# A change to a kernel

A Trainium2 kernel in raw Bass. Each change is traced through the code before it is run; then its result is given, and at the end why.

## The inputs

From the reference program:

~~~python
kernel_name = 'mk_vit_tower_d1_tok_img768_r4_52b52c'
~~~

The reference program's inputs, by name, type and shape:

~~~text
x: float32 [16, 96, 96, 3]
L0_tok_W_proj: float32 [768, 192]
L0_tok_b_proj: float32 [192]
L0_tok_pos_table: float32 [36, 192]
L0_attn_Wq: float32 [192, 384]
L0_attn_Wk: float32 [192, 384]
L0_attn_Wv: float32 [192, 192]
L0_attn_lambda_p: float32 [12, 1, 1]
L0_attn_Wo: float32 [192, 192]
L0_attn_bo: float32 [192]
L0_ffn_router_w: float32 [8, 192]
L0_ffn_probe_w: float32 [24, 192]
L0_ffn_router_emb: float32 [8, 24]
L0_ffn_fatigue: float32 [8]
L0_ffn_energy: float32 [8]
L0_ffn_w_fast1: float32 [8, 192, 768]
L0_ffn_w_slow1: float32 [8, 192, 768]
L0_ffn_h_fast1: float32 [8, 192, 768]
L0_ffn_m_gate1: float32 [8]
L0_ffn_b1: float32 [8, 768]
L0_ffn_w_fast2: float32 [8, 768, 192]
L0_ffn_w_slow2: float32 [8, 768, 192]
L0_ffn_h_fast2: float32 [8, 768, 192]
L0_ffn_m_gate2: float32 [8]
L0_ffn_b2: float32 [8, 192]
~~~

## The kernel

This version passes the check below. Parts that the changes do not touch are left out, as marked.

~~~python
from contextlib import ExitStack
import numpy as np
import concourse.bass as bass
from concourse import mybir
F32 = mybir.dt.float32
F32R = mybir.dt.float32r
F16 = mybir.dt.float16
I32 = mybir.dt.int32
U32 = mybir.dt.uint32
ALU = mybir.AluOpType
ACT = mybir.ActivationFunctionType
AX = mybir.AxisListType.X
IMAGES, SIDE, CH, PATCH = 16, 96, 3, 16
GRID = SIDE // PATCH
KEYS = GRID * GRID
TOK = IMAGES * KEYS
C = 192
KP = C // 2
PK = PATCH * PATCH * CH // 128
GROUPS = 2
GI = IMAGES // GROUPS
GT = TOK // GROUPS
TT = 96
NT = TOK // TT
TG = NT // GROUPS
HEADS, D = 12, 16
TRI = 3
ROWS = TRI * KEYS
NTRI = HEADS // TRI
QC = 4
E, HID = 8, 768
HC = HID // 128
CAP = 256
ST = CAP // 128
ROUNDS = -(-TOK // CAP)
XROW = C + 4
DR = 24
EPS = 1e-5
BEYOND = 4096.0
FALLBACK_LINKS = 12
SBANK = (4, 0)
QKBANK = (2, 3, 0, 1)
RANKBANK = (3, 1)
# ... lines 44 to 52 left out
SMALL = _next
def build(nc, patches, pos, wqk, wvo, small, w1, w2, wsmall, out):
    ctx = ExitStack()
    with ctx:
        def sb(name, shape, dt=F32):
            return ctx.enter_context(nc.sbuf_tensor(name, shape, dt))
        def sem(name):
            return ctx.enter_context(nc.semaphore(name))
        psum = ctx.enter_context(nc.psum_tensor("psum", [128, 8, 512], F32))
        bank = [psum[:, i, :] for i in range(8)]
        v_dram = nc.dram_tensor("v_rows", [2, TOK, C], F32, kind="Internal").ap()
        xs_dram = nc.dram_tensor("slot_rows", [E * CAP, XROW], F32, kind="Internal").ap()
        acc_dram = nc.dram_tensor("sum_rows", [TOK + CAP, C], F32, kind="Internal").ap()
# ... lines 66 to 73 left out
        PW = TOK + C
# ... lines 75 to 78 left out
        QKN = 2 * 2 * QC * 128
        VON = 2 * 2 * C
# ... lines 81 to 85 left out
        def small_of(name, rows=128):
            a, b = _cols[name]
            return sm[0:rows, a:b]
# ... lines 89 to 101 left out
        xT = sb("xT", [KP, 2, 2, GT], F32R)
        qb = sb("qb", [128, 2, QC, GI, 128], F16)
        kT = sb("kT", [128, 2, QC, GT], F16)
        vrow = sb("vrow", [TT, TG, 2, C])
        vb = sb("vb", [128, GROUPS * GI * 2 * 2 * TRI * D])
        vbd = vb[0:2 * KEYS, :].rearrange("p (g b a j n) -> p g b a j n", g=GROUPS, b=GI, a=2, j=TRI)
        ex = sb("ex", [ROWS, 3, 2 * NTRI, KEYS])
        dif = sb("dif", [ROWS, 4, NTRI, KEYS])
# ... lines 110 to 201 left out
        def at(eng, s, value):
            if not isinstance(value, int) or value > 0:
                eng.wait_ge(s, value)
# ... lines 205 to 207 left out
        def group(i):
            return i // TG, i % TG
# ... lines 210 to 214 left out
        def outputs(u):
            first = 2 * u * KEYS - u // (GI // 2) * GT
            src = bank[7][0:KP, 0:4 * KEYS].rearrange("p (b k n) -> p k b n", b=2, k=2)
            return src, [oT[:, s, :, first:first + 2 * KEYS].rearrange("p k (b n) -> p k b n", b=2)
                         for s in range(2)]
        def gain_w(n, part):
            return wsm[0:(KP if part == 0 else 128), n % E, HC + 2 + part:HC + 3 + part]
        def rounds_of(eng):
            eng.wait_ge(rounds_done, 1)
            return eng.value_load(rounds_i[0:1, 0:1], min_val=1, max_val=ROUNDS)
# ... lines 225 to 232 left out
        def _(sp):
# ... lines 234 to 238 left out
            def load1(r, e):
                at(sp, w_lo[0], E * r + e - 1)
                if isinstance(r, int) and r == 0 and e == 1:
                    sp.wait_ge(pw_lo, PK)
                sp.dma_start(stage1[0:KP, e % 2], w1[e]).then_inc(st1_in[e % 2], 16)
            def load2(r, e):
                at(sp, w_lo[1], E * r + e - 1)
                if isinstance(r, int) and r == 0 and e == 1:
                    sp.wait_ge(qk_lo0, 1)
                    sp.wait_ge(vo_lo, 1)
# ... lines 249 to 263 left out
            def fallback(r):
                for e in range(E):
                    load1(r, e)
                    load2(r, e)
# ... lines 268 to 272 left out
        def _(pe):
            mm = nc.tensor.matmul
            def three(out_, a, b, start, stop):
                mm(out_, a[0], b[0], start=start, stop=False)
                mm(out_, a[0], b[1], start=False, stop=False)
                return mm(out_, a[1], b[0], start=False, stop=stop)
# ... lines 279 to 286 left out
            for k in range(PK):
                pe.wait_ge(pw_lo, k + 1)
                for i in range(NT):
# ... lines 290 to 292 left out
                    if k == PK - 1:
                        last.then_inc(emb_ready, 1)
            def xT_tile(i):
                g, t = group(i)
                pe.wait_ge(xn_done, i + 1)
                at(pe, xT_lo, i - 1)
                if i == 0:
                    pe.wait_ge(rmat_done, 1)
                for k in range(2):
                    last = nc.tensor.transpose(bank[6 + i % 2][0:KP, k * TT:(k + 1) * TT],
                                               xnr[:, t, k * KP:(k + 1) * KP], ident[0:TT, 0:TT])
                last.then_inc(xT_ready, 1)
            def qk(g, chunks):
                pe.wait_ge(xT_lo, TG * (g + 1))
                pe.wait_ge(qk_lo0, 1)
                for m in chunks:
                    n = 2 * QC * g + m
                    if m >= 4:
                        pe.wait_ge(qk_lo, n - 3)
                    elif g and m < 2:
                        pe.wait_ge(v_taken, NT)
                    elif g:
                        pe.wait_ge(s_taken, GI)
                    else:
                        pe.wait_ge(emb_taken, QKBANK[m] + 1)
                    for k in range(2):
                        last = three(bank[QKBANK[n % 4]][:, 0:GT], [w[:, k, m % 2, m // 2, :] for w in wq],
                                     [xT[:, s, k, :] for s in range(2)], k == 0, k == 1)
                    last.then_inc(qk_ready, 1)
            def v(g):
                pe.wait_ge(vo_lo, 1)
                pe.wait_ge(xT_lo, TG * (g + 1))
                for t in range(TG):
                    i = TG * g + t
                    if i < 2:
                        pe.wait_ge(qk_lo, 2 * QC - 3 + i)
                    else:
                        pe.wait_ge(v_taken, i - 1)
                    for k in range(2):
                        last = three(bank[2 + i % 2][0:TT, 0:C],
                                     [xT[:, s, k, t * TT:(t + 1) * TT] for s in range(2)],
                                     [w[:, k, 0, :] for w in wv], k == 0, k == 1)
                    last.then_inc(v_ready, 1)
            def scores(b):
                g, bi = b // GI, b % GI
                at(pe, s_taken, b - 1)
                if b < 2:
                    pe.wait_ge(emb_taken, NT)
                if bi == 0:
                    pe.wait_ge(qk_lo, 2 * QC * (g + 1))
                for c in range(QC):
                    for t in range(2):
                        rows = slice(64 * t, 64 * t + 64)
                        o = psum[:, SBANK[b % 2] + t, c * KEYS:(c + 1) * KEYS]
                        last = three(o, [qb[rows, s, c, bi, :] for s in range(2)],
                                     [kT[rows, s, c, bi * KEYS:(bi + 1) * KEYS] for s in range(2)],
                                     True, True)
                last.then_inc(s_ready, 1)
            def dT_pair(u):
                pe.wait_ge(dif_done, 2 * u + 2)
                at(pe, dT_taken, u)
                if u == 0:
                    pe.wait_ge(xT_lo, NT)
                for m in range(4):
                    b = 2 * u + m // 2
                    last = nc.tensor.transpose(
                        bank[6][0:2 * KEYS, m * ROWS:(m + 1) * ROWS],
                        dif[:, b % 4, 2 * (m % 2):2 * (m % 2) + 2, :].rearrange("p j n -> p (j n)"),
                        identR)
                last.then_inc(dT_ready, 1)
            def pv_pair(u):
                g = u // (GI // 2)
                pe.wait_ge(dT_taken, u + 1)
                pe.wait_ge(v_in[g], 32)
                at(pe, oT_done, u)
                if u == 0:
                    pe.wait_ge(xT_lo, NT)
                for m in range(4):
                    bi = (2 * u + m // 2) % GI
                    for j in range(TRI):
                        last = mm(bank[7][2 * D * j:2 * D * (j + 1), m * KEYS:(m + 1) * KEYS],
                                  vbd[:, g, bi, m % 2, j, :],
                                  dT[:, u % 2, m, j * KEYS:(j + 1) * KEYS], start=True, stop=True)
                last.then_inc(pv_ready, 1)
            def wo(g):
                pe.wait_ge(oT_done, GI // 2 * (g + 1))
                pe.wait_ge(v_taken, NT)
                for t in range(TG):
                    i = TG * g + t
                    at(pe, h2_done, i - 1)
                    at(pe, rt_taken, g)
                    at(pe, rank_taken, g)
                    for k in range(2):
                        last = three(bank[2 + i % 2][0:TT, 0:C],
                                     [oT[:, s, k, t * TT:(t + 1) * TT] for s in range(2)],
                                     [w[:, k, 1, :] for w in wv], k == 0, k == 1)
                    last.then_inc(wo_ready, 1)
            def router(g):
                pe.wait_ge(h2_done, TG * (g + 1))
                at(pe, rank_taken, g)
                for t in range(TG + 1):
                    if t < TG:
                        i = TG * g + t
                        pe.wait_ge(x2_done, i + 1)
                        at(pe, x2T_taken, i)
                        for k in range(2):
                            last = nc.tensor.transpose(bank[3][0:KP, k * TT:(k + 1) * TT],
                                                       xrow[:, i, k * KP:(k + 1) * KP],
                                                       ident[0:TT, 0:TT])
                        last.then_inc(x2T_ready, 1)
                    if t > 0:
                        i = TG * g + t - 1
                        pe.wait_ge(x2T_taken, i + 1)
                        for k in range(2):
                            last = mm(bank[2][0:TT, (t - 1) * (2 * E + DR):t * (2 * E + DR)],
                                      x2T[:, i % 2, k, :], rmat[:, k, :], start=(k == 0), stop=(k == 1))
                        last.then_inc(rt_ready, 1)
            def ranks(g):
                pe.wait_ge(consts16, 2)
                pe.wait_ge(hots_done, g + 1)
                if g:
                    pe.wait_ge(s_taken, IMAGES)
                else:
                    pe.wait_ge(x2T_taken, TG)
                rb = bank[RANKBANK[g]]
                o = rb[0:TT, g * TG * E:(g + 1) * TG * E]
                mm(o, before16[:, :], hots[:, TG * g:TG * (g + 1), :].rearrange("p t e -> p (t e)"),
                   start=True, stop=False, skip_group_check=True)
                for j in range(TG * (g + 1) - 1):
                    first = max(j + 1, TG * g)
                    last = mm(rb[0:TT, first * E:(g + 1) * TG * E], ones16[:, 0:TT],
                              bc(hots[:, j, :], 1, TG * (g + 1) - first), start=False,
                              stop=(j == TG * (g + 1) - 2), skip_group_check=True)
                last.then_inc(rank_ready, 1)
            def counts():
                pe.wait_ge(oT_done, IMAGES // 2)
                for i in range(NT):
                    last = mm(bank[7][:, 0:E], ones16[:, :], hots[:, i, :], start=(i == 0), stop=(i == NT - 1))
                last.then_inc(count_ready, 1)
            for i in range(TG):
                xT_tile(i)
            qk(0, range(2 * QC))
            v(0)
            for i in range(TG, NT):
                xT_tile(i)
            v(1)
            for b in range(IMAGES):
                if b == GI - 1:
                    qk(1, range(0, 2))
                scores(b)
                if b >= 3 and b % 2:
                    dT_pair((b - 3) // 2)
                if b >= 4 and b % 2 == 0:
                    pv_pair((b - 4) // 2)
                if b == GI - 1:
                    qk(1, range(2, 2 * QC))
                if b == GI + 3:
                    wo(0)
                if b == GI + 5:
                    router(0)
                if b == IMAGES - 1:
                    ranks(0)
            pv_pair(IMAGES // 2 - 2)
            dT_pair(IMAGES // 2 - 1)
            pv_pair(IMAGES // 2 - 1)
            wo(1)
            router(1)
            ranks(1)
            counts()
            def slot_rows(r, e):
                pe.wait_ge(xs_in[e // 2], (r + 1) * 16)
                at(pe, xg_lo, E * r + e)
                if e == 0:
                    pe.wait_ge(s_taken, IMAGES)
                for k in range(2):
                    for s in range(ST):
                        last = nc.tensor.transpose(
                            bank[0][0:KP, k * CAP + s * 128:k * CAP + (s + 1) * 128],
                            xs[:, e * ST + s, k * KP:(k + 1) * KP], ident[:, :])
                last.then_inc(xg_ready, 1)
            def layer1(r, e, p):
                n = E * r + e
                if p == 0:
                    pe.wait_ge(xg_lo, n + 1)
                    pe.wait_ge(w_lo[0], n + 1)
                at(pe, relu_done, 3 * (n - 1) + p + 1)
                if isinstance(r, int) and n == 0:
                    pe.wait_ge(*((rank_taken, GROUPS), (rt_taken, GROUPS), (x2T_taken, NT))[p])
                for q in range(2):
                    for k in range(2):
                        last = three(bank[1 + p][:, q * CAP:(q + 1) * CAP],
                                     [w[e % 2][:, k, (2 * p + q) * 128:(2 * p + q + 1) * 128]
                                      for w in (w1h, w1l)],
                                     [xg[e % 2][:, s, k, :] for s in range(2)], k == 0, k == 1)
                last.then_inc(l1_ready, 1)
            def layer2(r, e, p):
                n = E * r + e
                pe.wait_ge(h_lo, 3 * n + p + 1)
                if p == 0:
                    pe.wait_ge(w_lo[1], n + 1)
                    at(pe, yT_done, n)
                    if isinstance(r, int) and n == 0:
                        pe.wait_ge(s_taken, IMAGES)
                for q in range(2):
                    for m in range(2):
                        c = 2 * p + q
                        last = three(bank[4 + m][0:KP, 0:CAP],
                                     [w[e % 2][:, c, m * KP:(m + 1) * KP] for w in (w2h, w2l)],
                                     [a[e % 2][:, c, :] for a in (hh, hl)], c == 0, c == HC - 1)
                if p == 2:
                    last.then_inc(y_ready, 1)
            def back(r, e):
                n = E * r + e
                pe.wait_ge(yT_done, n + 1)
                at(pe, yg_done, n)
                if isinstance(r, int) and n == 0:
                    pe.wait_ge(dT_taken, IMAGES // 2)
                for s in range(ST):
                    for m in range(2):
# ... lines 512 to 541 left out
        def _(act):
# ... lines 543 to 552 left out
            nc.scalar.activation(lam[:, :], small_of("lam", ROWS), ACT.Exp).then_inc(lam_done, 1)
            def xT_high(i):
                g, t = group(i)
                act.wait_ge(xT_ready, i + 1)
                if i == TG:
                    act.wait_ge(v_ready, TG)
                nc.scalar.activation(xT[:, 0, :, t * TT:(t + 1) * TT],
                                     bank[6 + i % 2][0:KP, 0:2 * TT].rearrange("p (k n) -> p k n", k=2),
                                     ACT.Copy).then_inc(xT_hi, 1)
            def qk_high(g):
                if g:
                    act.wait_ge(s_ready, GI * g)
                else:
                    act.wait_ge(q_zeroed, 1)
                for m in range(2 * QC):
                    n, c = 2 * QC * g + m, m // 2
                    act.wait_ge(qk_ready, n + 1)
                    src = bank[QKBANK[n % 4]][:, 0:GT]
                    if m % 2:
                        nc.scalar.activation(kT[:, 0, c, :], src, ACT.Copy).then_inc(qk_hi, 1)
                    else:
                        src = src.rearrange("p (b n) -> p b n", b=GI)
                        for j in range(TRI):
                            last = nc.scalar.activation(
                                qb[:, 0, c, :, j * KEYS:(j + 1) * KEYS], src, ACT.Copy,
                                scale=qmask[:, j:j + 1])
                        last.then_inc(qk_hi, 1)
            def v_rows(g):
                for t in range(TG):
                    i = TG * g + t
                    act.wait_ge(v_ready, i + 1)
                    if g:
                        act.wait_ge(v_out[0], 32)
                    if i == 0:
                        act.wait_ge(v_zeroed, 1)
                    for s in range(2):
                        last = nc.scalar.activation(
                            vrow[:, t, s, :].rearrange("p (m t n) -> p m t n", t=2, n=D)[:, :, s, :],
                            bank[2 + i % 2][0:TT, s * KP:(s + 1) * KP].rearrange("p (m n) -> p m n", n=D),
                            ACT.Copy)
                    last.then_inc(v_taken, 1)
                act.wait_ge(v_taken, TG * (g + 1))
                for s in range(2):
                    act.dma_start(v_dram[s, g * GT:(g + 1) * GT, :].rearrange("(t p) c -> p t c", p=TT),
                                  vrow[:, :, s, :]).then_inc(v_out[g], 16)
            def v_blocks(g):
                act.wait_ge(v_out[g], 32)
                for s in range(2):
                    act.dma_start(vbd[s * KEYS:(s + 1) * KEYS, g].rearrange("p b a j n -> p b (a j n)"),
                                  v_dram[s, g * GT:(g + 1) * GT, :].rearrange("(b p) n -> p b n", p=KEYS)) \
                       .then_inc(v_in[g], 16)
            def exps(b):
                act.wait_ge(s_taken, b + 1)
                nc.scalar.activation(ex[:, b % 3], ex[:, b % 3], ACT.Exp).then_inc(exp_done, 1)
            def dT_copy(u):
                act.wait_ge(dT_ready, u + 1)
                at(act, pv_ready, u - 1)
                nc.scalar.activation(dT[:, u % 2],
                                     bank[6][0:2 * KEYS, 0:4 * ROWS].rearrange("p (m n) -> p m n", m=4),
                                     ACT.Copy).then_inc(dT_taken, 1)
            def output_high(u):
                act.wait_ge(pv_ready, u + 1)
                if u == GI // 2:
                    act.wait_ge(wo_ready, TG)
                src, halves = outputs(u)
                nc.scalar.activation(halves[0], src, ACT.Copy).then_inc(oT_hi, 1)
            def x2T_copy(i):
                act.wait_ge(x2T_ready, i + 1)
                at(act, rt_ready, i - 1)
                nc.scalar.activation(x2T[:, i % 2],
                                     bank[3][0:KP, 0:2 * TT].rearrange("p (k n) -> p k n", k=2),
                                     ACT.Copy).then_inc(x2T_taken, 1)
            def gap_exp(g):
                act.wait_ge(gap_done, g + 1)
                nc.scalar.activation(gt[:, 1, :], gt[:, 0, :], ACT.Exp).then_inc(gexp_done, 1)
            def w_high(r, e, part):
                n = E * r + e
                act.wait_ge(w_sum[part], n + 1)
                if isinstance(r, int) and n < 2:
                    act.wait_ge(emb_ready, NT)
                if part == 0:
                    at(act, l1_ready, 3 * (n - 1))
                    src = stage1[0:KP, e % 2, 0, :]
                    dst = w1h[e % 2].rearrange("p k n -> p (k n)")
                else:
                    at(act, y_ready, n - 1)
                    src = stage2[:, e % 2, 0, :]
                    dst = w2h[e % 2].rearrange("p k n -> p (k n)")
                nc.scalar.activation(dst, src, ACT.Copy).then_inc(w_hi[part], 1)
            for i in range(TG):
                xT_high(i)
            qk_high(0)
            v_rows(0)
            for i in range(TG, NT):
                xT_high(i)
            v_rows(1)
            for b in range(IMAGES):
                exps(b)
                if b == 1:
                    v_blocks(0)
                if b == 3:
                    v_blocks(1)
                if b >= 3 and b % 2:
                    dT_copy((b - 3) // 2)
                if b >= 4 and b % 2 == 0:
                    output_high((b - 4) // 2)
                if b == GI - 1:
                    qk_high(1)
                if b == GI + 5:
                    for i in range(TG):
                        x2T_copy(i)
                if b == 2:
                    w_high(0, 0, 0)
                    w_high(0, 0, 1)
                if b == IMAGES - 1:
                    gap_exp(0)
            output_high(IMAGES // 2 - 2)
            dT_copy(IMAGES // 2 - 1)
            output_high(IMAGES // 2 - 1)
            w_high(0, 1, 0)
            for i in range(TG, NT):
                x2T_copy(i)
            w_high(0, 1, 1)
            gap_exp(1)
            def sum_init(g):
                act.wait_ge(h2_done, TG * (g + 1))
                act.dma_start(acc_dram[g * GT:(g + 1) * GT, :].rearrange("(t p) c -> p t c", p=TT),
                              h[:, TG * g:TG * (g + 1), :]).then_inc(acc_init, 16)
            def load_slots(r):
                act.wait_ge(scattered, (r + 1) * (2 * NT * 16))
                if isinstance(r, int):
                    act.wait_ge(s_ready, IMAGES)
                for j in range(4):
                    act.dma_start(xs[:, 4 * j:4 * j + 4, :],
                                  xs_dram.rearrange("(n p) c -> p n c", p=128)[:, 4 * j:4 * j + 4, :]) \
                       .then_inc(xs_in[j], 16)
            def slot_high(r, e):
                n = E * r + e
                act.wait_ge(xg_ready, n + 1)
                at(act, l1_ready, 3 * (n - 1))
                nc.scalar.activation(xg[e % 2][:, 0], bank[0][0:KP, :].rearrange("p (k n) -> p k n", k=2),
                                     ACT.Copy).then_inc(xg_hi, 1)
            def hidden(r, e, p):
                n = E * r + e
                j = 3 * n + p
                slot = (3 * e + p) % 2
                act.wait_ge(l1_ready, j + 1)
                at(act, sq_done, j - 1)
                if isinstance(r, int) and j == 0:
                    act.wait_ge(wsmall_in, 16)
                for q in range(2):
                    last = nc.scalar.activation(
                        relu[slot][:, q * CAP:(q + 1) * CAP], bank[1 + p][:, q * CAP:(q + 1) * CAP],
                        ACT.Relu, bias=wsm[:, e, 2 * p + q:2 * p + q + 1])
                last.then_inc(relu_done, 1)
                act.wait_ge(relu_done, j + 1)
                at(act, h_lo, j - 1)
                nc.scalar.activation(hsq[slot], relu[slot], ACT.Square).then_inc(sq_done, 1)
            def y_bias(r, e):
                n = E * r + e
                act.wait_ge(y_ready, n + 1)
                at(act, yb_ready, n)
                for m in range(2):
                    last = nc.scalar.activation(yT[:, m, :], bank[4 + m][0:KP, 0:CAP], ACT.Identity,
                                                bias=wsm[0:KP, e, HC + m:HC + m + 1])
# ... lines 718 to 722 left out
            for s in range(E + 1):
# ... lines 724 to 727 left out
                if s + 1 < E:
                    slot_high(0, s + 1)
                    if s >= 1:
                        w_high(0, s + 1, 0)
                if s < E:
                    hidden(0, s, 1)
                    if s >= 2:
                        w_high(0, s, 1)
                    hidden(0, s, 2)
            y_bias(0, E - 1)
            def fallback(r):
                act.wait_ge(yg_done, E * r)
                load_slots(r)
                for e in range(E):
                    w_high(r, e, 0)
                    w_high(r, e, 1)
                    slot_high(r, e)
                    for p in range(3):
# ... lines 746 to 749 left out
        def _(dve):
            vec = nc.vector
            links = [0]
            def link(ins, r=0):
                links[0] += 1
                ins.then_inc(dve_self, 1)
                dve.wait_ge(dve_self, links[0] + (0 if isinstance(r, int) else (r - 1) * FALLBACK_LINKS))
            dve.wait_ge(small_in, 16)
            vec.tensor_copy(before16[:, :], small_of("before", TT)).then_inc(consts16, 1)
# ... lines 759 to 771 left out
            def low(dst, src, hi):
                return vec.tensor_tensor(dst, src, hi.bitcast(F32), ALU.subtract)
# ... lines 774 to 789 left out
            def row_stats(ln, i, bnk, done):
                vec.tensor_tensor(h[:, i, :], bnk[0:TT, 0:C], h[:, i, :], ALU.add).then_inc(done, 1)
            def stats1(ln, i):
                vec.bn_stats(stats[:, ln, i, :], h[:, i, :]).then_inc(dve_self, 1)
                links[0] += 1
            def stats2(ln, i):
                vec.bn_aggr(mv[:, ln, i, :], stats[:, ln, i, :]).then_inc(mv_done, 1)
            def normalise(dst, ln, i):
                return vec.tensor_scalar(dst, h[:, i, :], mv[:, ln, i, 0:1], rstd[:, ln, i:i + 1],
                                         ALU.subtract, ALU.mult)
# ... lines 800 to 812 left out
            def ln1(g):
# ... lines 814 to 816 left out
                for t in range(TG):
                    normalise(xnr[:, t, :], 0, TG * g + t).then_inc(xn_done, 1)
            def xT_low(i):
                g, t = group(i)
                dve.wait_ge(xT_hi, i + 1)
                vec.tensor_tensor(xT[:, 1, :, t * TT:(t + 1) * TT],
                                  bank[6 + i % 2][0:KP, 0:2 * TT].rearrange("p (k n) -> p k n", k=2),
                                  xT[:, 0, :, t * TT:(t + 1) * TT].bitcast(F32), ALU.subtract) \
                    .then_inc(xT_lo, 1)
            def qk_low(g):
                for m in range(2 * QC):
                    n, c = 2 * QC * g + m, m // 2
                    dve.wait_ge(qk_hi, n + 1)
                    src = bank[QKBANK[n % 4]][:, 0:GT]
                    if m % 2:
                        vec.tensor_tensor(kT[:, 1, c, :], src, kT[:, 0, c, :], ALU.subtract) \
                            .then_inc(qk_lo, 1)
                    else:
                        src = src.rearrange("p (b n) -> p b n", b=GI)
                        for j in range(TRI):
                            cols = slice(j * KEYS, (j + 1) * KEYS)
                            last = vec.scalar_tensor_tensor(
                                qb[:, 1, c, :, cols], src, qmask[:, j:j + 1], qb[:, 0, c, :, cols],
                                ALU.mult, ALU.subtract)
                        last.then_inc(qk_lo, 1)
            def softmax_top(b):
                s = psum[0:ROWS, SBANK[b % 2]:SBANK[b % 2] + 2, 0:QC * KEYS] \
                    .rearrange("p t (c n) -> p c t n", c=QC)
                dve.wait_ge(s_ready, b + 1)
                vec.reduce_max(mx[:, b % 2, :].rearrange("p (c t) -> p c t", t=2), s, AX).then_inc(mx_done, 1)
                if b >= 1 and b != GI:
                    softmax_sum(b - 1)
                dve.wait_ge(mx_done, b + 1)
                at(dve, dif_done, b - 2)
                vec.tensor_tensor(ex[:, b % 3].rearrange("p (c t) n -> p c t n", t=2), s,
                                  bc(mx[:, b % 2, :].rearrange("p (c t) -> p c t", t=2), 3, KEYS),
                                  ALU.subtract) \
                    .then_inc(s_taken, 1)
                if b >= 1 and b != GI:
                    softmax_scale(b - 1)
            def softmax_sum(b):
                dve.wait_ge(exp_done, b + 1)
                vec.reduce_sum(den[:, b % 2, :], ex[:, b % 3], AX).then_inc(den_done, 1)
            def softmax_scale(b):
                dve.wait_ge(den_done, b + 1)
                at(dve, dif_done, b - 2)
                vec.reciprocal(rec[:, b % 3, :], den[:, b % 2, :]).then_inc(rec_done, 1)
            def output_low(u):
                dve.wait_ge(oT_hi, u + 1)
                src, halves = outputs(u)
                vec.tensor_tensor(halves[1], src, halves[0].bitcast(F32), ALU.subtract).then_inc(oT_done, 1)
            def residual(g):
                if g == 0:
                    dve.wait_ge(h_biased, 1)
                for i in range(TG * g, TG * g + TG):
                    dve.wait_ge(wo_ready, i + 1)
                    row_stats(1, i, bank[2 + i % 2], h2_done)
                dve.wait_ge(h2_done, TG * (g + 1))
                for i in range(TG * g, TG * g + TG):
                    stats1(1, i)
                dve.wait_ge(dve_self, links[0])
                for i in range(TG * g, TG * g + TG):
                    stats2(1, i)
            def ln2(g):
                dve.wait_ge(rstd_done, GROUPS + g + 1)
                for i in range(TG * g, TG * g + TG):
                    normalise(xrow[:, i, 0:C], 1, i).then_inc(x2_done, 1)
            def route_probe(g):
                dve.wait_ge(rt_ready, TG * (g + 1))
                vec.tensor_copy(rsc[:, :, :], bank[2][0:TT, 0:TG * (2 * E + DR)]
                                .rearrange("p (t n) -> p t n", t=TG)).then_inc(rt_taken, 1)
                dve.wait_ge(rt_taken, g + 1)
                link(vec.tensor_tensor(usq[:, :, :], rsc[:, :, 2 * E:], rsc[:, :, 2 * E:], ALU.mult))
                link(vec.reduce_sum(un[:, 0, :], usq[:, :, :], AX))
                vec.tensor_scalar(un[:, 1, :], un[:, 0, :], 1e-24, None, ALU.max).then_inc(un_clamped, 1)
            def route_choose(g):
                dve.wait_ge(un_pow, g + 1)
                link(vec.tensor_tensor(logit[:, :, :], rsc[:, :, E:2 * E], bc(un[:, 0, :], 2, E), ALU.mult))
                link(vec.tensor_tensor(logit[:, :, :], logit[:, :, :], rsc[:, :, 0:E], ALU.add))
                link(vec.tensor_tensor(logit[:, :, :], logit[:, :, :], bc(lconst[:, :], 1, TG), ALU.add))
                for t in range(TG):
                    vec.max(top[:, t, :], logit[:, t, :]).then_inc(dve_self, 1)
                links[0] += TG
                dve.wait_ge(dve_self, links[0])
                vec.tensor_tensor(gt[:, 0, :], top[:, :, 1], top[:, :, 0], ALU.subtract).then_inc(gap_done, 1)
                for t in range(TG):
                    vec.max_index(topi[:, t, :], top[:, t, :], logit[:, t, :]).then_inc(dve_self, 1)
                links[0] += TG
                dve.wait_ge(dve_self, links[0])
                tiles = slice(TG * g, TG * (g + 1))
                link(vec.tensor_copy(topf[:, tiles, :], topi[:, :, 0:2]))
                link(vec.tensor_tensor(
                    hot[:, :, :], bc(small_of("iota", TT), 1, 2 * TG),
                    bc(topf[:, tiles, :].rearrange("p t k -> p (t k)"), 2, E), ALU.is_equal))
                two = hot[:, :, :].rearrange("p (t k) e -> p t k e", k=2)
                vec.tensor_tensor(hots[:, tiles, :], two[:, :, 0, :], two[:, :, 1, :], ALU.add) \
                    .then_inc(hots_done, 1)
                link(vec.tensor_scalar(base[:, tiles, :], topf[:, tiles, :], float(CAP), None, ALU.mult))
                dve.wait_ge(gexp_done, g + 1)
                link(vec.tensor_scalar(gt[:, 2, :], gt[:, 1, :], 1.0, None, ALU.add))
                link(vec.reciprocal(gt[:, 3, :], gt[:, 2, :]))
                link(vec.tensor_tensor(xrow[:, tiles, C + 1], gt[:, 1, :], gt[:, 3, :], ALU.mult))
                vec.tensor_copy(xrow[:, tiles, C + 3], topf[:, tiles, 0])
                vec.tensor_tensor(xrow[:, tiles, C + 2], gt[:, 3, :], xrow[:, tiles, C + 1], ALU.subtract) \
                    .then_inc(row_done, 1)
            def route_rank(g):
                tiles = slice(TG * g, TG * (g + 1))
                dve.wait_ge(rank_ready, g + 1)
                src = bank[RANKBANK[g]][0:TT, g * TG * E:(g + 1) * TG * E].rearrange("p (t e) -> p t e", t=TG)
                vec.tensor_tensor(rk[:, :, :, :], hot[:, :, :].rearrange("p (t k) e -> p t k e", k=2),
                                  bc(src, 2, 2), ALU.mult).then_inc(rank_taken, 1)
                dve.wait_ge(rank_taken, g + 1)
                link(vec.reduce_sum(rank[:, tiles, :], rk[:, :, :, :], AX))
                place_rows(tiles, 0)
            def place_rows(tiles, r):
                a, b = rank[:, tiles, :], base[:, tiles, :]
                link(vec.tensor_scalar(live[:, 0, tiles, :], a, 0.0, None, ALU.is_ge), r)
                link(vec.scalar_tensor_tensor(live[:, 1, tiles, :], a, float(CAP), live[:, 0, tiles, :],
                                              ALU.is_lt, ALU.mult), r)
                link(vec.scalar_tensor_tensor(place[:, tiles, :], a, -BEYOND, b, ALU.add, ALU.add), r)
                link(vec.tensor_tensor(place[:, tiles, :], place[:, tiles, :], live[:, 1, tiles, :],
                                       ALU.mult), r)
                vec.tensor_scalar(idx[:, tiles, :], place[:, tiles, :], BEYOND, None, ALU.add) \
                    .then_inc(idx_done, 1)
            def count_rounds():
                dve.wait_ge(count_ready, 1)
                vec.tensor_copy(cnt[:, :], bank[7][:, 0:E]).then_inc(count_taken, 1)
                dve.wait_ge(count_taken, 1)
                link(vec.reduce_max(rounds_f[:, 0:1], cnt[:, :], AX))
                link(vec.tensor_scalar(rounds_f[:, 1:2], rounds_f[:, 0:1], float(CAP), 1.0,
                                       ALU.is_gt, ALU.add))
                for k in range(2, ROUNDS):
                    link(vec.tensor_scalar(rounds_f[:, 2:3], rounds_f[:, 0:1], float(k * CAP), None,
                                           ALU.is_gt))
                    link(vec.tensor_tensor(rounds_f[:, 1:2], rounds_f[:, 1:2], rounds_f[:, 2:3], ALU.add))
                vec.tensor_copy(rounds_i[:, :], rounds_f[:, 1:2]).then_inc(rounds_done, 1)
# ... lines 953 to 966 left out
            def staged(e, part, row):
                return stage1[0:KP, e % 2, row, :] if part == 0 else stage2[:, e % 2, row, :]
            def w_total(r, e, part):
                dve.wait_ge(w_added[part], E * r + e + 1)
                if isinstance(r, int) and e == 0:
                    dve.wait_ge(wsmall_in, 16)
                vec.scalar_tensor_tensor(staged(e, part, 0), staged(e, part, 0), gain_w(e, part),
                                         staged(e, part, 1), ALU.mult, ALU.add).then_inc(w_sum[part], 1)
            def w_low(r, e, part):
                dve.wait_ge(w_hi[part], E * r + e + 1)
                hi, lo = ((w1h, w1l), (w2h, w2l))[part]
                flat = "p k n -> p (k n)"
                low(lo[e % 2].rearrange(flat), staged(e, part, 0), hi[e % 2].rearrange(flat)) \
                    .then_inc(w_lo[part], 1)
            def slot_low(r, e):
                dve.wait_ge(xg_hi, E * r + e + 1)
                low(xg[e % 2][:, 1], bank[0][0:KP, :].rearrange("p (k n) -> p k n", k=2),
                    xg[e % 2][:, 0]).then_inc(xg_lo, 1)
            def hidden_halves(r, e, p):
                n = E * r + e
                j = 3 * n + p
                src = hsq[(3 * e + p) % 2].rearrange("p (q n) -> p q n", q=2)
                cs = slice(2 * p, 2 * p + 2)
                dve.wait_ge(sq_done, j + 1)
                at(dve, y_ready, n - 1)
                vec.tensor_copy(hh[e % 2][:, cs, :], src).then_inc(h_hi, 1)
                dve.wait_ge(h_hi, j + 1)
                low(hl[e % 2][:, cs, :], src, hh[e % 2][:, cs, :]).then_inc(h_lo, 1)
            def gated(r, e):
                n = E * r + e
                dve.wait_ge(yb_ready, n + 1)
                dve.wait_ge(sidx_done, r + 1)
                at(dve, added, (n - 1) * ST * 16)
                for s in range(ST):
                    last = vec.tensor_scalar(yg[e % 2][:, s, :], bank[6][:, s * C:(s + 1) * C],
                                             sgate[:, e * ST + s:e * ST + s + 1], None, ALU.mult)
                last.then_inc(yg_done, 1)
            dve.wait_ge(pos_biased, 1)
            embedded(0)
            embedded(1)
            ln1(0)
            embedded_stats(1)
            for i in range(TG):
                xT_low(i)
            ln1(1)
            qk_low(0)
            w_total(0, 0, 0)
            w_total(0, 0, 1)
            for i in range(TG, NT):
                xT_low(i)
            for b in range(IMAGES):
                softmax_top(b)
                if b >= 4 and b % 2 == 0:
                    output_low((b - 4) // 2)
                if b == GI - 1:
                    w_low(0, 0, 0)
                    w_low(0, 0, 1)
                    softmax_sum(b)
                    softmax_scale(b)
                    qk_low(1)
                if b == GI + 3:
                    residual(0)
                if b == GI + 4:
                    ln2(0)
                if b == GI + 6:
                    route_probe(0)
                if b == IMAGES - 1:
                    route_choose(0)
            softmax_sum(IMAGES - 1)
            softmax_scale(IMAGES - 1)
            output_low(IMAGES // 2 - 2)
            route_rank(0)
            output_low(IMAGES // 2 - 1)
            w_total(0, 1, 0)
            residual(1)
            w_total(0, 1, 1)
            ln2(1)
            w_low(0, 1, 0)
            route_probe(1)
            route_choose(1)
            route_rank(1)
            count_rounds()
            w_low(0, 1, 1)
            slot_low(0, 0)
            for s in range(E + 1):
                if 1 <= s and s + 1 < E:
                    w_total(0, s + 1, 0)
                if s < E:
                    hidden_halves(0, s, 0)
                if s == 0:
                    slots(0)
                if s >= 2:
                    gated(0, s - 2)
                if s + 1 < E:
                    slot_low(0, s + 1)
                if 2 <= s < E:
                    w_total(0, s, 1)
                if 1 <= s and s + 1 < E:
                    w_low(0, s + 1, 0)
                if s < E:
                    hidden_halves(0, s, 1)
                if 2 <= s < E:
                    w_low(0, s, 1)
                if s < E:
                    hidden_halves(0, s, 2)
            gated(0, E - 1)
            before = links[0]
            def fallback(r):
                dve.wait_ge(scattered, r * (2 * NT * 16))
                link(vec.tensor_scalar(rank[:, :, :], rank[:, :, :], -float(CAP), None, ALU.add), r)
                place_rows(slice(0, NT), r)
                dve.wait_ge(added, r * (E * ST * 16))
                link(vec.tensor_scalar(cnt[:, :], cnt[:, :], -float(CAP), None, ALU.add), r)
                slots(r)
                for e in range(E):
                    w_total(r, e, 0)
                    w_total(r, e, 1)
                    w_low(r, e, 0)
                    w_low(r, e, 1)
                    slot_low(r, e)
                    for p in range(3):
                        hidden_halves(r, e, p)
                    gated(r, e)
                assert links[0] - before == FALLBACK_LINKS
            more_rounds(dve, fallback)
        @block.gpsimd
        def _(pool):
            gp = nc.gpsimd
            links = [0]
            def link(ins):
                links[0] += 1
                ins.then_inc(pool_self, 1)
                pool.wait_ge(pool_self, links[0])
# ... lines 1100 to 1111 left out
            def hold(k):
                gp.tensor_tensor(held[:, k:k + 1], zero[0:1, 0:1], zero[0:1, 1:2], ALU.add)
            def inverse_std(ln, g):
                tiles = slice(TG * g, TG * (g + 1))
                pool.wait_ge(mv_done, (ln * GROUPS + g + 1) * TG)
                link(gp.tensor_scalar(rstd[:, ln, tiles], mv[:, ln, tiles, 1], EPS, 1.0, ALU.add, ALU.mult))
                gp.tensor_tensor(rstd[:, ln, tiles], rstd[:, ln, tiles], nhalf[0:TT, 0:TG], ALU.pow) \
                    .then_inc(rstd_done, 1)
            def difference(b):
                pool.wait_ge(rec_done, b + 1)
                if b == 0:
                    pool.wait_ge(lam_done, 1)
                link(gp.tensor_tensor(rec[:, b % 3, NTRI:], rec[:, b % 3, NTRI:], lam[:, :], ALU.mult))
                link(gp.tensor_tensor(ex[:, b % 3], ex[:, b % 3], bc(rec[:, b % 3, :], 2, KEYS), ALU.mult))
                at(pool, dT_ready, (b - 4) // 2 + 1 if b >= 4 else 0)
                gp.tensor_tensor(dif[:, b % 4], ex[:, b % 3, 0:NTRI], ex[:, b % 3, NTRI:], ALU.subtract) \
                    .then_inc(dif_done, 1)
            def w_add(r, e, part):
                s = (st1_in, st2_in)[part][e % 2]
                pool.wait_ge(s, (E // 2 * r + e // 2 + 1) * 16)
                a = stage1[0:KP, e % 2] if part == 0 else stage2[:, e % 2]
                gp.tensor_tensor(a[:, 1, :], a[:, 1, :], a[:, 2, :], ALU.add).then_inc(w_added[part], 1)
            def probe_norm(g):
                pool.wait_ge(un_clamped, g + 1)
                gp.tensor_tensor(un[:, 0, :], un[:, 1, :], nhalf[0:TT, 0:TG], ALU.pow).then_inc(un_pow, 1)
            def scatter(i, k):
                pool.indirect_dma_start(
                    xs_dram, bass.IndirectOffsetOnAxis(ap=idx[:, i, k:k + 1], axis=0), xrow[:, i, :], None,
                    bounds_check=E * CAP - 1, oob_is_err=False).then_inc(scattered, 16)
            def add_rows(r, e):
                n = E * r + e
                pool.wait_ge(yg_done, n + 1)
                at(pool, added, n * ST * 16)
                pool.wait_ge(acc_init, GROUPS * 16)
                if not isinstance(r, int):
                    hold(e)
                for s in range(ST):
                    j = e * ST + s
                    pool.indirect_dma_start(
                        acc_dram, bass.IndirectOffsetOnAxis(ap=sidx[:, j:j + 1], axis=0),
                        yg[e % 2][:, s, :], None, compute_op=ALU.add).then_inc(added, 16)
            def scatter_rows(g):
                pool.wait_ge(idx_done, g + 1)
                pool.wait_ge(row_done, g + 1)
                for i in range(TG * g, TG * (g + 1)):
                    for k in range(2):
                        scatter(i, k)
            inverse_std(0, 0)
            w_add(0, 0, 0)
            inverse_std(0, 1)
            w_add(0, 0, 1)
            pool.dma_start(xs_dram.rearrange("(n p) c -> p n c", p=128), bc(zero[:, :], 1, E * ST)) \
                .then_inc(zero_out, 16)
            pool.dma_start(acc_dram[TOK:, :].rearrange("(n p) c -> p n c", p=128),
                           bc(zero[:, 0:C], 1, ST)).then_inc(zero_out, 16)
            w_add(0, 1, 0)
            w_add(0, 1, 1)
            pool.wait_ge(xn_done, NT)
            gp.tensor_tensor(h[:, :, :], h[:, :, :], bc(small_of("bo", TT), 1, NT), ALU.add) \
                .then_inc(h_biased, 1)
            for b in range(IMAGES):
                difference(b)
                if b == GI + 2:
                    inverse_std(1, 0)
                if b == GI + 6:
                    probe_norm(0)
            pool.wait_ge(zero_out, 32)
            scatter_rows(0)
            inverse_std(1, 1)
            w_add(0, 2, 0)
            probe_norm(1)
            w_add(0, 2, 1)
            scatter_rows(1)
            for part in range(2):
                w_add(0, 3, part)
            for s in range(E + 2):
                if 4 <= s + 2 < E:
                    w_add(0, s + 2, 0)
                if s >= 2:
                    add_rows(0, s - 2)
                if 4 <= s + 1 < E:
                    w_add(0, s + 1, 1)
            def fallback(r):
                pool.wait_ge(idx_done, GROUPS + r)
                for j in range(4):
                    pool.wait_ge(xs_in[j], r * 16)
                hold(E)
                for i in range(NT):
                    for k in range(2):
                        scatter(i, k)
                for e in range(E):
                    w_add(r, e, 0)
                    w_add(r, e, 1)
                    add_rows(r, e)
            more_rounds(pool, fallback)
_INPUTS = ("patches", "pos", "wqk", "wvo", "small", "w1", "w2", "wsmall")
def kernel(**inputs):
    import concourse.bacc as bacc
    from concourse.bass_utils import run_bass_kernel_spmd as run
    a = {k: np.asarray(v) for k, v in inputs.items()}
    f = "L0_ffn_"
    x = a["x"].reshape(IMAGES, GRID, PATCH, GRID, PATCH, CH).transpose(2, 4, 5, 0, 1, 3)
    chunks = lambda m, n: m.reshape(n, m.shape[0] // n, *m.shape[1:]).swapaxes(0, 1)
    arrays = {}
    arrays["patches"] = np.concatenate([chunks(x.reshape(PATCH * PATCH * CH, TOK), PK),
                                        chunks(a["L0_tok_W_proj"], PK)], axis=2)
    arrays["pos"] = chunks(np.tile(a["L0_tok_pos_table"], (IMAGES, 1)), NT)
    wqk = np.zeros((KP, 2, 2, QC, 128), np.float32)
    for j, name in enumerate(("L0_attn_Wq", "L0_attn_Wk")):
        w = chunks(a[name], 2).reshape(KP, 2, QC, 2, TRI * D)
        for t in range(2):
            wqk[:, :, j, :, 64 * t:64 * t + TRI * D] = w[:, :, :, t, :]
    arrays["wqk"] = wqk.reshape(KP, -1)
    wo = chunks(a["L0_attn_Wo"], 2).reshape(2, TRI, D, 2, C).swapaxes(0, 1).reshape(KP, 2, C)
    wvc = a["L0_attn_Wv"].reshape(C, 2, 2, TRI * D).swapaxes(1, 2).reshape(C, C)
    arrays["wvo"] = np.stack([chunks(wvc, 2), wo], 2).reshape(KP, -1)
    arrays["w1"] = np.stack([a[f + n].reshape(E, 2, KP, HID).swapaxes(1, 2).reshape(E, KP, W1N)
                             for n in ("w_slow1", "w_fast1", "h_fast1")], 2)
# ... lines 1230 to 1238 left out
    def put(name, value):
        lo, hi = _cols[name]
        s[0:value.shape[0], lo:hi] = value.reshape(value.shape[0], -1)
# ... lines 1242 to 1247 left out
    put("energy", np.tile(a[f + "energy"], (128, 1)))
    put("fatigue", np.tile(a[f + "fatigue"], (128, 1)))
    put("iota", np.tile(np.arange(E, dtype=np.float32), (128, 1)))
# ... lines 1251 to 1253 left out
    put("expert", np.tile((n // ST).astype(np.float32), (128, 1)))
    put("bo", np.tile(a["L0_attn_bo"], (128, 1)))
    put("bp", np.tile(a["L0_tok_b_proj"], (128, 1)))
# ... lines 1257 to 1263 left out
    ins = [nc.dram_tensor(k, v.shape, mybir.dt.from_np(v.dtype), kind="ExternalInput").ap()
           for k, v in arrays.items()]
    out = nc.dram_tensor("out_rows", (TOK, C), F32, kind="ExternalOutput").ap()
    build(nc, *ins, out)
    r = run(nc, [arrays], core_ids=[0])
    return r.results[0]["out_rows"].reshape(IMAGES, KEYS, C)
~~~

## The check

Each version is built for the chip and then run in the instruction-level simulator with its race detector on. The run must end, and the outputs must be finite and agree with the reference within bounds. A version can fail by a data race, a semaphore race, a deadlock, NaN or inf, wrong values, a read of memory that it has not written, or a refusal by the build. The simulator fills memory that was never written with NaN and refuses most reads of bytes that still belong to an earlier tile.

## Change 1, to the kernel above

~~~diff
--- before.py
+++ after.py
@@ -433,27 +433,27 @@
                 xT_tile(i)
             qk(0, range(2 * QC))
             v(0)
-            for i in range(TG, NT):
-                xT_tile(i)
-            v(1)
             for b in range(IMAGES):
                 if b == GI - 1:
                     qk(1, range(0, 2))
                 scores(b)
-                if b >= 3 and b % 2:
-                    dT_pair((b - 3) // 2)
+                if b < TG:
+                    xT_tile(TG + b)
+                if b == TG:
+                    v(1)
+                if b >= 5 and b % 2:
+                    pv_pair((b - 5) // 2)
                 if b >= 4 and b % 2 == 0:
-                    pv_pair((b - 4) // 2)
+                    dT_pair((b - 4) // 2)
                 if b == GI - 1:
                     qk(1, range(2, 2 * QC))
-                if b == GI + 3:
+                if b == GI + 4:
                     wo(0)
-                if b == GI + 5:
-                    router(0)
-                if b == IMAGES - 1:
-                    ranks(0)
+            dT_pair(IMAGES // 2 - 2)
+            router(0)
             pv_pair(IMAGES // 2 - 2)
             dT_pair(IMAGES // 2 - 1)
+            ranks(0)
             pv_pair(IMAGES // 2 - 1)
             wo(1)
             router(1)
@@ -643,32 +643,31 @@
                 xT_high(i)
             qk_high(0)
             v_rows(0)
-            for i in range(TG, NT):
-                xT_high(i)
-            v_rows(1)
             for b in range(IMAGES):
+                if b < TG:
+                    xT_high(TG + b)
                 exps(b)
                 if b == 1:
                     v_blocks(0)
-                if b == 3:
+                if b == TG:
+                    v_rows(1)
+                if b == TG + 2:
                     v_blocks(1)
-                if b >= 3 and b % 2:
-                    dT_copy((b - 3) // 2)
                 if b >= 4 and b % 2 == 0:
-                    output_high((b - 4) // 2)
+                    dT_copy((b - 4) // 2)
+                if b >= 5 and b % 2:
+                    output_high((b - 5) // 2)
                 if b == GI - 1:
                     qk_high(1)
-                if b == GI + 5:
-                    for i in range(TG):
-                        x2T_copy(i)
-                if b == 2:
-                    w_high(0, 0, 0)
-                    w_high(0, 0, 1)
-                if b == IMAGES - 1:
-                    gap_exp(0)
+            dT_copy(IMAGES // 2 - 2)
+            for i in range(TG):
+                x2T_copy(i)
             output_high(IMAGES // 2 - 2)
+            w_high(0, 0, 0)
             dT_copy(IMAGES // 2 - 1)
+            gap_exp(0)
             output_high(IMAGES // 2 - 1)
+            w_high(0, 0, 1)
             w_high(0, 1, 0)
             for i in range(TG, NT):
                 x2T_copy(i)
@@ -1012,40 +1011,39 @@
             qk_low(0)
             w_total(0, 0, 0)
             w_total(0, 0, 1)
-            for i in range(TG, NT):
-                xT_low(i)
             for b in range(IMAGES):
                 softmax_top(b)
-                if b >= 4 and b % 2 == 0:
-                    output_low((b - 4) // 2)
+                if b < TG:
+                    xT_low(TG + b)
+                if b >= 6 and b % 2 == 0:
+                    output_low((b - 6) // 2)
                 if b == GI - 1:
-                    w_low(0, 0, 0)
-                    w_low(0, 0, 1)
                     softmax_sum(b)
                     softmax_scale(b)
                     qk_low(1)
-                if b == GI + 3:
+                if b == GI + 5:
                     residual(0)
-                if b == GI + 4:
+                if b == GI + 6:
                     ln2(0)
-                if b == GI + 6:
-                    route_probe(0)
-                if b == IMAGES - 1:
-                    route_choose(0)
             softmax_sum(IMAGES - 1)
             softmax_scale(IMAGES - 1)
+            output_low(IMAGES // 2 - 3)
+            route_probe(0)
+            route_choose(0)
             output_low(IMAGES // 2 - 2)
             route_rank(0)
             output_low(IMAGES // 2 - 1)
+            w_low(0, 0, 0)
+            residual(1)
             w_total(0, 1, 0)
-            residual(1)
+            ln2(1)
+            w_low(0, 0, 1)
             w_total(0, 1, 1)
-            ln2(1)
-            w_low(0, 1, 0)
             route_probe(1)
             route_choose(1)
             route_rank(1)
             count_rounds()
+            w_low(0, 1, 0)
             w_low(0, 1, 1)
             slot_low(0, 0)
             for s in range(E + 1):
@@ -1171,10 +1169,9 @@
                 .then_inc(h_biased, 1)
             for b in range(IMAGES):
                 difference(b)
-                if b == GI + 2:
+                if b == GI + 4:
                     inverse_std(1, 0)
-                if b == GI + 6:
-                    probe_norm(0)
+            probe_norm(0)
             pool.wait_ge(zero_out, 32)
             scatter_rows(0)
             inverse_std(1, 1)
~~~

### Trace

1. The diff in order, with KEYS=36, IMAGES=16, GI=8, NT=6, TG=3.
 - PE: `xT_tile(3..5)` moves inside b=0..2 (banks 6/7, `xT_ready`). `v(1)` goes to b=3 (banks 2/3, `v_ready`). `dT_pair` goes to even b≥4 (bank 6) and `pv_pair` to odd b≥5 (bank 7). `wo(0)` goes from b=11 to b=12. `router(0)` and `ranks(0)` move after the loop.
 - ACT: `xT_high(3..5)`, `v_rows(1)`, `v_blocks(1)`, `dT_copy`, `output_high`, `x2T_copy`, `w_high(0,0,*)` and `gap_exp(0)` move.
 - DVE: `xT_low(3..5)` goes to b=0..2, and `output_low` to (b-6)//2 on even b≥6. `residual(0)` goes from b=11 to b=13 and `ln2(0)` from b=12 to b=14. `route_probe(0)`, `route_choose(0)` and `w_low(0,0,*)` go after the loop.
 - Pool: `inverse_std(1,0)` goes from b=10 to b=12, and `probe_norm(0)` after the loop.

2. Transposes inside the loop. Could `xT_tile(3)` overwrite a bank still being read? It writes bank 7, last used by tile 1, behind `at(pe, xT_lo, i - 1)` = 2, so `xT_low(1)` has finished. Tile 4 waits 3 (bank 6, tile 2 read), and tile 5 waits 4 (bank 7, tile 3 read). On the SBUF side, `xT_high(3)` replaces columns of `xT` that group 0 used; `act.wait_ge(v_ready, TG)` at `i == TG` holds it until v(0) is complete, and qk(0) precedes v(0) in PE order, in which matmuls complete. `xnr` was written by `ln1(1)`, whose first lines are left out; the `xn_done` wait of i+1 orders the transpose's read.

3. Can these moved steps block each other? PE issues scores(0), then tile 3. ACT at b=0 takes `xT_high(3)`, then exps(0). DVE runs softmax_top(0), needing `s_ready` 1, then `xT_low(3)`. At PE b=2, tile 5 needs `xT_lo` 4, which DVE delivers at b=0. v(1) at b=3 needs `xT_lo` 6, delivered by DVE b=2, which needs only scores(2). Its i=5 needs `v_taken` 4, from ACT's `v_rows(1)` at b=3 after exps(3); exps(3) needs softmax_top(3), and scores(3) precedes v(1). No cycle appears here.

4. `v_rows(1)` rewrites `vrow` after `act.wait_ge(v_out[0], 32)`, so group 0's stores have landed. `v_blocks(1)` at b=5 waits `v_out[1]` 32, and its reader `pv_pair(4)` waits `v_in[1]` 32.

5. dT and pv pairs. dT_pair(0) at b=4 waits `dif_done` 2 and `xT_lo` 6, so bank 6 is free of xT readers. dT_copy(0) runs at ACT b=4. pv_pair(0) at b=5 waits `dT_ready` 1 through the name `dT_taken`, that is, the copy itself. output_high(0) is at ACT b=5 and output_low(0) at DVE b=6. pv_pair(1) at b=7 waits `oT_done` 1, met at DVE b=6, whose scores(6) are already issued. dT_pair(1) at b=6 waits `dT_taken` 1. The wording in this step about `dT_ready` is corrected here: the wait is on `dT_taken`, incremented by `dT_copy`. In a middle trip, pv_pair(3) at b=11 waits `oT_done` 3, and output_low(2) runs at DVE b=10.

6. Does the ring of four `dif` slots stall? `difference(4)` waits `dT_ready` 1, given by dT_pair(0) at PE b=4, which needs `dif_done` 2 only. softmax_top(7) needs `dif_done` 5, reachable then. The mid-loop qk(1) chunks 0 and 1 wait `v_taken` 6, met after ACT b=3; chunks 2 and 3 wait `s_taken` 8, and softmax_top(7) follows scores(7), issued before them. This part stays live.

7. wo(0). PE at b=12 runs scores(12), dT_pair(4), then wo(0). Its first wait is `pe.wait_ge(oT_done, GI // 2 * (g + 1))` = 4. output_low(3) runs at DVE b=12 ((12-6)//2=3), after softmax_top(12), which needs `s_ready` 13; scores(12) gives it. output_high(3) runs at ACT b=11 after pv_pair(3). The wait is met.

8. Inside wo(0), `at(pe, h2_done, i - 1)` gives -1 for i=0 and 0 for i=1, both skipped. For i=2 the value is 1, and `at` emits `eng.wait_ge(h2_done, 1)`. Who increments `h2_done`? The printed writer is `residual`, through `row_stats(1, i, bank[2 + i % 2], h2_done)`. `residual(0)` now runs in DVE's loop under `if b == GI + 5`, that is b=13, after `softmax_top(13)`.

9. Is softmax_top(13) reachable while PE sits in wo(0)? It begins with `dve.wait_ge(s_ready, b + 1)` = 14. `s_ready` rises once per `scores` call, so scores(0..12) leave it at 13. scores(13) belongs to PE trip b=13, behind wo(0) in the same stream. PE waits for `h2_done` 1; DVE waits for `s_ready` 14. Could PE run scores(13) ahead? The Trainium skill's TensorE page limits its reordering to pulling LDWEIGHTS ahead; MATMULs stay in program order, so `s_ready` cannot reach 14.

10. Was the pairing different before? Earlier wo(0) followed scores(11) on PE, and residual(0) followed softmax_top(11) on DVE, so `s_ready` 12 was available. The two moves are by one and by two trips, which opens the one-trip gap. DVE's b=12 body (softmax_top, output_low(3)) has nothing else that raises `h2_done`.

11. Remaining places, briefly. `inverse_std(1,0)` at Pool b=12 waits `mv_done` 9, which needs residual(0); it joins the stall behind the same cycle. The tail order (router(0), ranks(0), `w_low(0,0,*)`) lies past the stop. The SP stream is partly left out, as are `fallback`, `slots`, `back` and `more_rounds`; none is a printed source of `h2_done`.

12. Weighing: the accesses before b=12 are ordered by the waits traced in steps 2 to 6, and no race was found there. The PE and DVE cycle at wo(0), tile 2, holds on every schedule, since both waits sit in fixed program order. The forecast is a hang: PE stuck on `h2_done` ≥ 1, DVE on `s_ready` ≥ 14, ACT and Pool starved after them.

Verdict before the run: it deadlocks (chance of passing: 2 in 100).

### Result

The version deadlocked.

~~~text
DeadlockException: Deadlock detected!
simulate(): machine quiescent with 45 timeline(s) still parked — deadlock:
  core 0 I-2950: parked on SemWait { wait: SyncWait { sync_type: semaphore, id: 160, ant_name: Some("s_taken"), wait_mode: sem_ge_imm, wait_value: Some(14), wait_reg: None }, receive_overhead_ns: 8 }
  core 0 I-3950: parked on SemWait { wait: SyncWait { sync_type: semaphore, id: 159, ant_name: Some("s_ready"), wait_mode: sem_ge_imm, wait_value: Some(14), wait_reg: None }, receive_overhead_ns: 7 }
  core 0 I-4955: parked on SemWait { wait: SyncWait { sync_type: semaphore, id: 164, ant_name: Some("rec_done"), wait_mode: sem_ge_imm, wait_value: Some(13), wait_reg: None }, receive_overhead_ns: 35 }
  core 0 I-69: parked on SemWait { wait: SyncWait { sync_type: semaphore, id: 197, ant_name: Some("w1_lo"), wait_mode: sem_ge_imm, wait_value: Some(1), wait_reg: None }, receive_overhead_ns: 0 }
  core 0 I-908: parked on SemWait { wait: SyncWait { sync_type: semaphore, id: 172, ant_name: Some("h2_done"), wait_mode: sem_ge_imm, wait_value: Some(1), wait_reg: None }, receive_overhead_ns: 29 }
[cut]
~~~

## Trying a fix

Steps 8 and 9 found it: `h2_done` 1 parks PE in `wo(0)`, `s_ready` 14 parks DVE in `softmax_top(13)`; `s_taken` 14 and `rec_done` 13 follow. `residual(0)` belongs at DVE trip 12, behind `output_low(3)`; this keeps the changed place of `wo(0)`. The message is cut.

~~~diff
--- before.py
+++ after.py
@@ -1022,5 +1022,5 @@
                     softmax_scale(b)
                     qk_low(1)
-                if b == GI + 5:
+                if b == GI + 4:
                     residual(0)
                 if b == GI + 6:
~~~

At trip 12 `softmax_top(12)` needs only `s_ready` 13, and `output_low(3)` gives `wo(0)` its `oT_done` 4; `residual(0)` then raises `h2_done` without `scores(13)`. Pool's `inverse_std(1, 0)` follows `difference(12)`, fed by `softmax_top(13)`, so `ln2(0)` at trip 14 is served. The tail's waits, recounted, form no cycle. The remaining risk is a hidden fault: storage shared through left-out lines, or the left-out SP order against the later `w_low(0, 0, 0)`. Chance of passing: 82 in 100.

The patched version passed the check.

The run confirms that the cycle is gone in the simulator; the patched version was not run on a chip. The patch cures the fault and gives up one of the two trips by which `residual(0)` was moved: it now precedes `softmax_top(13)`. Moving `wo(0)` to `b == GI + 5` is another place to mend by the printed waits; it was not run. "needs only `s_ready` 13" is false: `softmax_top(12)` also waits `dif_done` 10, `exp_done` 12, `den_done` 12 and `mx_done` 13.

## Why change 1 failed

The rule is that a wait in an in-order stream may not need, directly or through other engines, an increment that is reached only after work that stands later in the same stream; here that work is `scores(13)`, one trip later. It comes from the code's waits and each stream's order. Before the change the block and its consumer shared a trip, whose scores had already been issued. A chip would hang too, since the waits are real semaphores (not run).

The trace in hindsight. The trace's forecast was right. Steps 8 and 9 decided it, and step 10's pairing holds.

Step 5 is false in first writing, "waits `dT_ready` 1 through the name `dT_taken`": the code has `pe.wait_ge(dT_taken, u + 1)`, which the step itself then corrects. Two uses of "only" are too strong. In step 3, DVE b=2 needs more than scores(2): `softmax_sum(1)` waits `exp_done` 2 and `xT_low(5)` waits `xT_hi` 6, which needs tile 5. In step 6, dT_pair(0) also waits `xT_lo` 6, as step 5 says. PE issues the work behind these extra waits ahead of the steps concerned, so both conclusions stand. Step 11 is false in saying that `inverse_std(1,0)` joins the stall: Pool stops before it in the same trip, at the `rec_done` 13 wait of `difference(12)`, which needs the `softmax_scale(12)` inside `softmax_top(13)`. Step 2 names the left-out start of `ln1`, but its order rests on the printed `xn_done` wait.

The failing run settles the early doubts only for progress up to the stall; the pass of the patched version settles the rest for the simulator, the tail and the left-out SP order included. No second fault showed.

To carry over. When work is moved in the stream of an in-order engine, check for each wait that the move affects whether its increment is reached only after work that stands later in the waiting stream. A producer and its consumer moved by different numbers of loop trips are one way to make such a cycle.
